# A change to a kernel

A Trainium2 kernel in raw Bass for eight cores. Each change is traced through the code before it is run; then its result is given, and at the end why.

## The inputs

The reference program's inputs, by name, type and shape, before any split over the cores:

~~~text
L0_attn_x: float32 [2, 2048, 256]
L0_attn_wq: float32 [256, 256]
L0_attn_bq: float32 [256]
L0_attn_wu: float32 [256, 256]
L0_attn_bu: float32 [256]
L0_ffn_ln_gamma: float32 [256]
L0_ffn_ln_beta: float32 [256]
L0_ffn_fc1_q: int32 [256, 1024]
L0_ffn_fc1_scales: float32 [2, 1024]
L0_ffn_fc1_bias: float32 [1024]
L0_ffn_fc2_q: int32 [1024, 256]
L0_ffn_fc2_scales: float32 [8, 256]
L0_ffn_fc2_bias: float32 [256]
~~~

## The kernel

This version passes the check below. Parts that the changes do not touch are left out, as marked.

~~~python
from contextlib import ExitStack
import numpy as np
import concourse.bass as bass
import concourse.mybir as mybir
F32 = mybir.dt.float32
F32R = mybir.dt.float32r
I32 = mybir.dt.int32
ALU = mybir.AluOpType
ACT = mybir.ActivationFunctionType
AX = mybir.AxisListType
NCORES = 8
P = 128
EMB = 256
HD = 16
CH = EMB // HD
ROWS = 512
GROUPS = ROWS // P
EH = EMB // P
PLACES = CH // EH
F = 1024
FC = F // P
EPS = 1e-5
SCALE = float(EMB) ** -0.5
BOUND_LIMIT = 60.0
EXACT_INTEGER = 4096.0
LARGEST_EXP = 85.0
RSQRT_GUESS = float(0x5F3759DF + 0x40000000 - 0x00400000)
QT = 512
QS = P * CH // QT
VW = 32
K_ROWS = 4 * HD
COPIES = P // K_ROWS
LATER = GROUPS - 1
WARM = (34, 6, 6, 18)
HIDDEN_STEPS = 6
REST_STEPS = 10
RING = 6
SCORE_SLOTS = 3
CHUNKS = GROUPS * CH
HALVES = 2 * CHUNKS
NEWTON = 3
TURN_X, PROJECT_Q, ROWS_Q, TURN_H, TOP, FC1, FC2 = 0, 2, 4, 6, 8, 9, 9 + EH * FC
SIDE = FC2 + EH * FC
PROJECT_FROM = 4
FIRST_SIDE = 2
FULL_PERIODS = range(1, 14)
def pe_order():
    steps, half, t = [(range(0, SCORE_SLOTS), False, range(0), False)], SCORE_SLOTS, 0
    for period in range(-(-CHUNKS // 3)):
        full = period in FULL_PERIODS
        for halves, before, chunks, behind in ((2, full, 1, True), (3, full, 2, False), (1, False, 0, not full)):
            steps.append((range(half, min(half + halves, HALVES)), before, range(t, min(t + chunks, CHUNKS)), behind))
            half, t = steps[-1][0].stop, steps[-1][2].stop
    return steps
STEPS = pe_order()
def side_order():
    places, unit, projected = {}, 0, 0
    for i, (halves, before, chunks, behind) in enumerate(STEPS):
        for behind_chunks, wanted, weighed in ((False, before, chunks.start), (True, behind, chunks.stop)):
            g, c = divmod(weighed - 1, CH)
            if not wanted or weighed <= FIRST_SIDE or weighed - 1 >= CHUNKS - 1 or (c < 1 and g) or c > CH - 2:
                continue
            if projected < g and c >= PROJECT_FROM:
                places[i, behind_chunks] = ("project", projected), weighed - 1, halves.stop - 1
                projected += 1
            elif unit < SIDE:
                places[i, behind_chunks] = unit, weighed - 1, halves.stop - 1
                unit += 1
    assert unit == SIDE and projected == GROUPS - 1
    return places
SIDE_PLACES = side_order()
SIDE_AT = {unit: weighed for unit, weighed, _ in SIDE_PLACES.values() if unit in range(SIDE)}
SCORED_AT = {unit: half for unit, _, half in SIDE_PLACES.values()}
ORDER_OF_SIDES = [unit for unit, _, _ in SIDE_PLACES.values()]
SIDES_BEFORE_PROJECT = [ORDER_OF_SIDES.index(("project", g)) - g for g in range(GROUPS - 1)]
HEAD_OF_SIDE = [(SIDE_AT[n] - 1) // CH for n in range(SIDE)]
WEIGHED_BEFORE = {n: chunks.start for halves, _, chunks, _ in STEPS for n in halves}
for n in range(RING, HALVES):
    assert (n - RING) // 2 < WEIGHED_BEFORE[n]
def build_program():
    nc = bass.Bass("TRN2", target_bir_lowering=False, num_devices=NCORES)
    def dram(name, shape, dt=F32, kind="ExternalInput"):
        return nc.dram_tensor(name, shape, dt, kind=kind).ap()
    n_columns = 5 * EH + FC + FC * EH + EH * FC
    x_rows = dram("x_rows", [GROUPS, P, EMB])
    x_cols = dram("x_cols", [EH, P, ROWS])
    wq_t = dram("wq_t", [P, EH, EMB])
    wu_t = dram("wu_t", [P, EH, EMB])
    fc1_q = dram("fc1_q", [P, EH * F], I32)
    fc2_q = dram("fc2_q", [P, FC * EMB], I32)
    columns = dram("columns", [P, n_columns])
    bq_row = dram("bq_row", [1, EMB])
    out_cols = dram("out_cols", [EH, P, ROWS], kind="ExternalOutput")
    with ExitStack() as ctx:
        def sb(name, shape, dt=F32):
            return ctx.enter_context(nc.sbuf_tensor(name, shape, dt))
        def sem(name):
            return ctx.enter_context(nc.semaphore(name))
        with ExitStack() as early:
            w1_again = early.enter_context(nc.sbuf_tensor("w1_again", [P, EH * F], I32))
            w2_again = early.enter_context(nc.sbuf_tensor("w2_again", [P, FC * EMB], I32))
            w_lo = early.enter_context(nc.sbuf_tensor("w_lo", [P, FC * EMB], F32R))
            w1_int = early.enter_context(nc.sbuf_tensor("w1_int", [P, EH * F], I32))
            w2_int = early.enter_context(nc.sbuf_tensor("w2_int", [P, FC * EMB], I32))
            key_rows = early.enter_context(nc.sbuf_tensor("key_rows", [P, CH, 2 * COPIES, 2, HD], F32R))
            query_rows = early.enter_context(nc.sbuf_tensor("query_rows", [P, CH, 2, 2, HD], F32R))
            q0_hi = early.enter_context(nc.sbuf_tensor("q0_hi", [P, CH, HD], F32R))
            q0_lo = early.enter_context(nc.sbuf_tensor("q0_lo", [P, CH, HD], F32R))
        ring = sb("ring", [P, RING, 2 * QT])
        y_hi = sb("y_hi", [P, FC, ROWS], F32R)
        y_lo = sb("y_lo", [P, FC, ROWS], F32R)
        keys = sb("keys", [P, GROUPS, CH, P], F32R)
        queries = sb("queries", [P, GROUPS, PLACES, P], F32R)
        values = sb("values", [P, GROUPS, CH, VW])
        x_in = sb("x_in", [P, GROUPS, EMB])
        xT = sb("xT", [P, EH, ROWS])
        xn = sb("xn", [P, GROUPS, EMB])
        hn = sb("hn", [P, GROUPS, EMB])
        xnT = sb("xnT", [P, EH, ROWS])
        hT = sb("hT", [P, EH, ROWS])
        hT_hi = sb("hT_hi", [P, EH, ROWS], F32R)
        hT_lo = sb("hT_lo", [P, EH, ROWS], F32R)
        wq_sb = sb("wq_sb", [P, EH, EMB])
        wu_sb = sb("wu_sb", [P, EH, EMB])
        w1_hi = sb("w1_hi", [P, EH * F], F32R)
        w2_hi = sb("w2_hi", [P, FC * EMB], F32R)
        cols = sb("cols", [P, n_columns])
        bq_sb = sb("bq_sb", [1, EMB])
        q_hi = sb("q_hi", [P, LATER, EH, P], F32R)
        q_lo = sb("q_lo", [P, LATER, EH, P], F32R)
        q_cols = sb("q_cols", [P, LATER, EH, P])
        own_diag = sb("own_diag", [P, LATER, P])
        q_sq = sb("q_sq", [P, GROUPS, EMB])
        y_pre = sb("y_pre", [P, 3, ROWS])
        u = sb("u", [P, EH, ROWS])
        b2_half = sb("b2_half", [P, EH])
        s2_quarter = sb("s2_quarter", [P, EH, FC])
        ident = sb("ident", [P, P])
        ones = sb("ones", [P, P])
        ones_r = sb("ones_r", [2, P], F32R)
        warm_exp = sb("warm_exp", [P, 1])
        stats = sb("stats", [P, GROUPS, 6])
        ln_mv = sb("ln_mv", [P, GROUPS, 2])
        ln_half = sb("ln_half", [P, GROUPS])
        ln_rstd = sb("ln_rstd", [P, GROUPS])
        ln_tmp = sb("ln_tmp", [P, GROUPS])
        length2 = sb("length2", [P, GROUPS, CH])
        own_top = sb("own_top", [P, GROUPS])
        head_top = sb("head_top", [P, GROUPS])
        shift = sb("shift", [P, GROUPS])
        w_top = sb("w_top", [P, 2])
        excess = sb("excess", [P, 3])
        excess_top = sb("excess_top", [P, 1])
        excess_all = sb("excess_all", [1, 1])
        wide = sb("wide", [1, 1], I32)
        rden = sb("rden", [P, QT // VW])
        res = sb("res", [P, 2, EH, P])
        acc_T = sb("acc_T", [P, QT])
        attn = sb("attn", [P, EH, P])
        attn_T = sb("attn_T", [P, EH, P])
        y_tanh = [x_in[:, 2 * b:2 * b + 2, :].rearrange("p g e -> p (g e)") for b in range(2)]
        y = [xn[:, 2 * b:2 * b + 2, :].rearrange("p g e -> p (g e)") for b in range(2)]
        s_cols = hT[:, :, :].rearrange("p h n -> p (h n)").rearrange("p (g h n) -> p g h n", h=EH, n=P)
        half_max = q_hi[:, 0, 0, :].bitcast(F32).rearrange("p (t h) -> p t h", h=2)
        row_max = q_hi[:, 0, 1, 0:CHUNKS].bitcast(F32)
        neg = q_hi[0:CHUNKS, 1, 0, :].bitcast(F32)
        neg_hi = q_lo[0:CHUNKS, 0, 0, :]
        neg_lo = q_lo[0:CHUNKS, 0, 1, :]
        gate = hn[:, :, :].rearrange("p g e -> p (g e)").rearrange("p (h n) -> p h n", h=EH)
        gate_den = q_sq[:, :, :].rearrange("p g e -> p (g e)").rearrange("p (h n) -> p h n", h=EH)
        at = 0
        def column(n):
            nonlocal at
            at += n
            return cols[:, at - n:at]
        bq_c, bu_c, gamma_c, beta_c, b2_c = (column(EH) for _ in range(5))
        b1_c = column(FC)
        s1_c = column(FC * EH).rearrange("p (f k) -> p f k", k=EH)
        s2_c = column(EH * FC)
        scores_ps = ctx.enter_context(nc.psum_tensor("scores", [P, SCORE_SLOTS * 2 * QT], F32))
        accs_ps = ctx.enter_context(nc.psum_tensor("accs", [P, 2 * QT], F32))
        score_ps = [scores_ps[:, i * 2 * QT:(i + 1) * 2 * QT] for i in range(SCORE_SLOTS)]
        acc_ps = [accs_ps[:, 0:QT], accs_ps[:, QT:2 * QT]]
        bank = [scores_ps[:, i * QT:(i + 1) * QT] for i in range(2 * SCORE_SLOTS)]
        x_loaded = [sem(f"x_loaded{g}") for g in range(GROUPS)]
        wq_loaded = sem("wq_loaded")
        cols_loaded = sem("cols_loaded")
        w_loaded = [sem("w1_loaded"), sem("w2_loaded")]
        late_loaded = sem("late_loaded")
        bq_loaded = sem("bq_loaded")
        ident_ready = sem("ident_ready")
        ones_ready = sem("ones_ready")
        ones_r_ready = sem("ones_r_ready")
        value_ones_ready = sem("value_ones_ready")
        ln_step = [sem("ln_first_step"), sem("ln_rest_step"), sem("ln_h_step")]
        xn_ready = [sem("xn_first_ready"), sem("xn_rest_ready")]
        hn_ready = sem("hn_ready")
        x0_turned = sem("x0_turned")
        xnT_ready = [sem("xnT_first_ready"), sem("xnT_rest_ready")]
        q0_in_psum = sem("q0_in_psum")
        q0_hi_ready = sem("q0_hi_ready")
        q0_lo_ready = sem("q0_lo_ready")
        key_hi_spread = sem("key_hi_spread")
        key_lo_spread = sem("key_lo_spread")
        query_hi_spread = sem("query_hi_spread")
        query_lo_spread = sem("query_lo_spread")
        query_bank_turned = sem("query_bank_turned")
        key_bank_turned = sem("key_bank_turned")
        queries0_ready = sem("queries0_ready")
        keys0_ready = sem("keys0_ready")
        q_cols_ready = sem("q_cols_ready")
        q_hi_ready = sem("q_hi_ready")
        q_lo_ready = sem("q_lo_ready")
        stacked = [None] + [sem(f"stacked{g}") for g in range(1, GROUPS)]
        q_sq_ready = sem("q_sq_ready")
        values_ready = sem("values_ready")
        length2_ready = sem("length2_ready")
        own_top_ready = sem("own_top_ready")
        own_diag_ready = sem("own_diag_ready")
        tops_in_psum = sem("tops_in_psum")
        head_top_ready = sem("head_top_ready")
        shift_ready = sem("shift_ready")
        neg_ready = sem("neg_ready")
        neg_whole_ready = sem("neg_whole_ready")
        shift_stacked = sem("shift_stacked")
        hT_hi_ready = sem("hT_hi_ready")
        hT_lo_ready = sem("hT_lo_ready")
        w_hi_ready = sem("w_hi_ready")
        w_lo_ready = sem("w_lo_ready")
        side_in_psum = sem("side_in_psum")
        side_free = sem("side_free")
        y_tanh_ready = sem("y_tanh_ready")
        y_ready = sem("y_ready")
        y_hi_ready = sem("y_hi_ready")
        y_lo_ready = sem("y_lo_ready")
        halves_ready = sem("halves_ready")
        u_seeded = sem("u_seeded")
        clamped_ready = sem("clamped_ready")
        exp_u_ready = sem("exp_u_ready")
        gate_den_ready = sem("gate_den_ready")
        gate_rec_ready = sem("gate_rec_ready")
        gate_ready = sem("gate_ready")
        excess_ready = sem("excess_ready")
        check_in_psum = sem("check_in_psum")
        wide_ready = sem("wide_ready")
        scored = sem("scored")
        exped = sem("exped")
        pv_done = sem("pv_done")
        acc_turned = sem("acc_turned")
        rden_ready = sem("rden_ready")
        attn_ready = sem("attn_ready")
        attn_T_ready = sem("attn_T_ready")
        s_in_psum = sem("s_in_psum")
        s_saved = sem("s_saved")
        gated = sem("gated")
        res_ready = sem("res_ready")
# ... lines 257 to 263 left out
        PARTS = [slice(0, 1), slice(1, GROUPS)]
        def rows_of(g):
            return slice(g * P, (g + 1) * P)
        def rows_of_part(n):
            return slice(PARTS[n].start * P, PARTS[n].stop * P)
        def side_count(again, n):
            return SIDE + n - FC1 + 1 if again else n + 1
        def group_count(again, g):
            return again * GROUPS + g
        def shift_rows(g):
            return (y_hi if g < 2 else y_lo)[0:2, (g % 2) * FC // 2:(g % 2 + 1) * FC // 2, :]\
                .rearrange("r f n -> r (f n)").rearrange("r (c b n) -> r b c n", b=COPIES, n=P)
        STACKS = 2 * COPIES * 4
        def s_place(g, h):
            return acc_ps[g % 2][:, h * P:(h + 1) * P] if g < GROUPS - 1 else bank[h][:, 0:P]
# ... lines 279 to 282 left out
        def _(sp):
# ... lines 284 to 293 left out
            def stack(g, part, key_place, query_place):
                flat = part[:, g - 1, :, :].bitcast(F32)
                for copy in range(COPIES):
                    for place in key_place:
                        start = copy * K_ROWS + place * HD
                        sp.dma_start(keys[start:start + HD, g, :, :].bitcast(F32)
                                     .rearrange("d (c h) n -> d c (h n)", h=EH),
                                     flat.rearrange("p h n -> p (h n)")).then_inc(stacked[g], 16)
                    for place in query_place:
                        start = copy * K_ROWS + place * HD
                        sp.dma_start(queries[start:start + HD, g, :, :].bitcast(F32), flat[:, copy, :])\
                            .then_inc(stacked[g], 16)
# ... lines 306 to 310 left out
            def store(again):
                for g in range(GROUPS):
                    if g < GROUPS - 1:
                        sp.wait_ge(res_ready, again * (GROUPS - 1) + g + 1)
                    else:
                        sp.wait_ge(last_res_ready, EH * (again + 1))
                    sp.dma_start(out_cols[:, :, rows_of(g)].rearrange("h p n -> p h n"), res[:, g % 2, :, :])\
                        .then_inc(stored[g % 2], 16)
            def stack_shift(row, tile):
                for half, shifts in enumerate((y_hi, y_lo)):
                    sp.dma_start(shifts[row:row + 1, :, :].bitcast(F32).rearrange("p f n -> p (f n)"),
                                 tile[half * CHUNKS // 2:(half + 1) * CHUNKS // 2, :].bitcast(F32)).then_inc(shift_stacked, 16)
            store(0)
            sp.wait_ge(wide_ready, 1)
# ... lines 325 to 337 left out
        def _(pool):
# ... lines 339 to 346 left out
            def square(g):
                pool.wait_ge(values_ready, g + 1)
                pool.tensor_tensor(q_sq[:, g, :].rearrange("p (c d) -> p c d", d=HD), values[:, g, :, 0:HD],
                                   values[:, g, :, 0:HD], ALU.mult).then_inc(q_sq_ready, 1)
            def round_weights(n):
                pool.wait_ge(w_loaded[n], 16)
                pool.tensor_scalar((w1_hi, w2_hi)[n][:, :], (w1_int, w2_int)[n][:, :], -128.0, 1.0,
                                   ALU.add, ALU.mult).then_inc(w_hi_ready, 1)
# ... lines 355 to 358 left out
            def split_q(h):
                pool.wait_ge(q_cols_ready, h + 1)
                pool.tensor_scalar(q_hi[:, :, h, :], q_cols[:, :, h, :], 1.0, 0.0, ALU.mult, ALU.add).then_inc(q_hi_ready, 1)
                pool.wait_ge(q_hi_ready, h + 1)
                pool.tensor_tensor(q_lo[:, :, h, :], q_cols[:, :, h, :], q_hi[:, :, h, :].bitcast(F32), ALU.subtract)\
                    .then_inc(q_lo_ready, 1)
# ... lines 365 to 369 left out
            for h in range(EH):
                pool.wait_ge(side_free, side_count(0, TURN_H + h))
                pool.tensor_scalar(hT_hi[:, h, :], hT[:, h, :], 1.0, 0.0, ALU.mult, ALU.add).then_inc(hT_hi_ready, 1)
                pool.wait_ge(hT_hi_ready, h + 1)
# ... lines 374 to 392 left out
            def finish(again):
                for g in range(GROUPS - 1):
                    n = group_count(again, g)
                    pool.wait_ge(s_saved, EH * (n + 1))
                    if again * 2 + g >= 2:
                        pool.wait_ge(stored[g % 2], 16 * (again * 2 + g // 2))
                    pool.tensor_tensor(res[:, g % 2, :, :], s_cols[:, g, :, :], gate[:, :, rows_of(g)], ALU.mult)\
                        .then_inc(gated, 1)
                    pool.wait_ge(gated, again * (GROUPS - 1) + g + 1)
                    pool.tensor_tensor(res[:, g % 2, :, :], res[:, g % 2, :, :], xT[:, :, rows_of(g)], ALU.add)\
                        .then_inc(res_ready, 1)
# ... lines 404 to 414 left out
        def _(act):
# ... lines 416 to 430 left out
            def tanh(again, f):
                n = again * FC + f
                act.wait_ge(side_free, side_count(again, FC1 + EH * f + EH - 1))
                if n >= 2:
                    act.wait_ge(y_ready, n - 1)
                act.activation(y_tanh[f % 2], y_pre[:, f % 3, :], ACT.Tanh, scale=0.5).then_inc(y_tanh_ready, 1)
            def exp_u(again, h):
                act.wait_ge(clamped_ready, again * EH + h + 1)
                act.activation(gate_den[:, h, :], gate_den[:, h, :], ACT.Exp, scale=-1.0).then_inc(exp_u_ready, 1)
            def exponential(again, n):
                g = n // (2 * CH)
                if not again and n % (2 * CH) == 0:
                    act.wait_ge(shift_ready, min(g, 1) + 1)
                act.wait_ge(scored, again * HALVES + n + 1)
                act.activation(ring[:, n % RING, :], score_ps[n % SCORE_SLOTS], ACT.Exp,
                               bias=0.0 if again else shift[:, g:g + 1], scale=SCALE).then_inc(exped, 1)
            for n in range(HALVES):
                exponential(0, n)
                for f in range(FC):
# ... lines 450 to 456 left out
            with act.If(is_wide):
                for f in range(FC):
                    tanh(1, f)
                for h in range(EH):
                    exp_u(1, h)
                for n in range(HALVES):
                    exponential(1, n)
        @block.vector
        def _(dve):
            def layer_norm(src, dst, groups, step, loaded, done):
                count = 0
                def link(ins):
                    nonlocal count
                    count += 1
                    ins.then_inc(step, 1)
# ... lines 472 to 508 left out
            def save_values(g, source):
                return dve.tensor_copy(values[:, g, :, 0:HD].rearrange("p (c h) d -> p h c d", h=EH),
                                       source.rearrange("p (h d c) -> p h c d", h=EH, d=HD))
            def lengths(g):
                dve.wait_ge(q_sq_ready, g + 1)
                dve.tensor_reduce(length2[:, g, :], q_sq[:, g, :].rearrange("p (c d) -> p c d", d=HD), AX.X, ALU.add)\
                    .then_inc(length2_ready, 1)
            def own_tops(first, last):
                dve.wait_ge(length2_ready, last)
                dve.tensor_reduce(own_top[:, first:last], length2[:, first:last, :], AX.X, ALU.max).then_inc(own_top_ready, 1)
                dve.wait_ge(own_top_ready, min(first, 1) + 1)
                for g in range(first, last):
                    dve.tensor_scalar(own_diag[:, max(g - 1, 0), :], ident[:, :], own_top[:, g:g + 1], None, ALU.mult)\
                        .then_inc(own_diag_ready, 1)
            def head_shifts(first, last, source):
                dve.tensor_reduce(head_top[:, first:last], source.rearrange("p (g n) -> p g n", n=P), AX.X, ALU.max)\
                    .then_inc(head_top_ready, 1)
                dve.wait_ge(head_top_ready, min(first, 1) + 1)
                dve.tensor_scalar(shift[:, first:last], head_top[:, first:last], -SCALE, None, ALU.mult)\
                    .then_inc(shift_ready, 1)
# ... lines 529 to 547 left out
            def save_keys0(i):
                dve.wait_ge(key_bank_turned, i + 1)
                dve.tensor_copy(keys[:, 0, i * 4:(i + 1) * 4, :].rearrange("p c n -> p (c n)"), key_bank[i])\
                    .then_inc(keys0_ready, 1)
# ... lines 552 to 565 left out
            def bank_of(again, n):
                return acc_ps[1 if again else (HEAD_OF_SIDE[n] + 1) % 2]
            def turn_h(h):
                n = TURN_H + h
                dve.wait_ge(side_in_psum, n + 1)
                dve.tensor_scalar(hT[:, h, :], bank_of(0, n), gamma_c[:, h:h + 1], beta_c[:, h:h + 1],
                                  ALU.mult, ALU.add).then_inc(side_free, 1)
            def fc1_sum(again, f, k):
                n, m = FC1 + EH * f + k, again * FC + f
                dve.wait_ge(side_in_psum, side_count(again, n))
                pre = y_pre[:, f % 3, :]
                if k == 0:
                    if m >= 3:
                        dve.wait_ge(y_ready, m - 2)
                    dve.tensor_scalar(pre, bank_of(again, n), s1_c[:, f, 0:1], b1_c[:, f:f + 1], ALU.mult, ALU.add)\
                        .then_inc(side_free, 1)
                else:
                    dve.wait_ge(side_free, side_count(again, n - 1))
                    dve.scalar_tensor_tensor(out=pre, in0=bank_of(again, n), scalar=s1_c[:, f, 1:2], in1=pre,
                                             op0=ALU.mult, op1=ALU.add).then_inc(side_free, 1)
            def hidden(again, f):
                m = again * FC + f
                dve.wait_ge(y_tanh_ready, m + 1)
                if m >= 2:
                    dve.wait_ge(y_lo_ready, m - 1)
                dve.scalar_tensor_tensor(out=y[f % 2], in0=y_tanh[f % 2], scalar=1.0, in1=y_pre[:, f % 3, :],
                                         op0=ALU.add, op1=ALU.mult).then_inc(y_ready, 1)
            def seed_u(again):
                dve.wait_ge(halves_ready, 2)
                dve.wait_ge(xnT_ready[0], 1)
                dve.wait_ge(xnT_ready[1], EH)
                for h in range(EH):
                    dve.tensor_scalar(u[:, h, :], xnT[:, h, :], b2_half[:, h:h + 1], None, ALU.add).then_inc(u_seeded, 1)
            def add_z(again, h, f):
                n = FC2 + FC * h + f
                dve.wait_ge(side_in_psum, side_count(again, n))
                if f == 0:
                    dve.wait_ge(u_seeded, EH * (again + 1))
                else:
                    dve.wait_ge(side_free, side_count(again, n - 1))
                dve.scalar_tensor_tensor(out=u[:, h, :], in0=bank_of(again, n), scalar=s2_quarter[:, h, f:f + 1],
                                         in1=u[:, h, :], op0=ALU.mult, op1=ALU.add).then_inc(side_free, 1)
            def clamp_u(again, h):
                dve.wait_ge(side_free, side_count(again, FC2 + FC * (h + 1) - 1))
                dve.tensor_scalar(gate_den[:, h, :], u[:, h, :], LARGEST_EXP, -LARGEST_EXP, ALU.min, ALU.max)\
                    .then_inc(clamped_ready, 1)
            def gate_reciprocal(again, h, g):
                dve.wait_ge(gate_den_ready, again * EH + h + 1)
                dve.reciprocal(gate[:, h, rows_of(g)], gate_den[:, h, rows_of(g)]).then_inc(gate_rec_ready, 1)
# ... lines 615 to 642 left out
            def save_s(again, g):
# ... lines 644 to 651 left out
                for h in range(EH):
                    dve.wait_ge(s_in_psum, EH * n + h + 1)
                    s_part, bias = s_place(g, h), bu_c[:, h:h + 1]
                    if g < GROUPS - 1:
                        dve.tensor_scalar(s_cols[:, g, h, :], s_part, bias, None, ALU.add).then_inc(s_saved, 1)
                    else:
                        dve.scalar_tensor_tensor(out=s_cols[:, g, h, :], in0=s_part, scalar=bias, in1=gate[:, h, rows_of(g)],
                                                 op0=ALU.add, op1=ALU.mult).then_inc(s_saved, 1)
                if g == GROUPS - 1:
                    for h in range(EH):
                        dve.wait_ge(s_saved, EH * n + h + 1)
                        dve.tensor_tensor(res[:, g % 2, h, :], s_cols[:, g, h, :], xT[:, h, rows_of(g)], ALU.add)\
                            .then_inc(last_res_ready, 1)
            def excesses(part):
                if part < 2:
                    dve.wait_ge(w_hi_ready, part + 1)
                    dve.tensor_reduce(w_top[:, part:part + 1], (w1_hi, w2_hi)[part][:, :].bitcast(F32), AX.X, ALU.max,
                                      apply_absolute_value=True).then_inc(excess_ready, 1)
                    return
                dve.wait_ge(length2_ready, GROUPS)
# ... lines 672 to 678 left out
            def side(n):
                if n < PROJECT_Q:
# ... lines 681 to 683 left out
                    dve.wait_ge(xnT_ready[1], h + 1)
                    dve.sem_inc(side_free, 1)
                elif n < ROWS_Q:
                    h = n - PROJECT_Q
# ... lines 688 to 690 left out
                    dve.wait_ge(q_cols_ready, h + 1)
                    dve.sem_inc(side_free, 1)
                elif n < TURN_H:
                    groups = (1, 2) if n == ROWS_Q else (3,)
# ... lines 695 to 697 left out
                    dve.wait_ge(values_ready, groups[-1] + 1)
                    dve.sem_inc(side_free, 1)
                elif n < TOP:
                    turn_h(n - TURN_H)
# ... lines 702 to 705 left out
                elif n == TOP:
                    dve.wait_ge(side_in_psum, n + 1)
                    head_shifts(1, GROUPS, bank_of(0, n)[:, 0:LATER * P])
                    dve.wait_ge(shift_ready, 2)
                    dve.sem_inc(side_free, 1)
                elif n < FC2:
                    fc1_sum(0, *divmod(n - FC1, EH))
# ... lines 713 to 724 left out
                if n >= FC2 and (n - FC2 + 1) % FC == 0:
                    clamp_u(0, (n - FC2) // FC)
            def side_at(i, behind):
                if (i, behind) in SIDE_PLACES:
                    what = SIDE_PLACES[i, behind][0]
                    if what in range(SIDE):
                        side(what)
                    else:
                        save_s(0, what[1])
            for i, (_, _, chunks, _) in enumerate(STEPS):
                side_at(i, False)
                for t in chunks:
                    g, c = divmod(t, CH)
                    if c == CH - 1 and g < GROUPS - 1:
# ... lines 739 to 743 left out
                    for q in range(GROUPS):
                        if t == SIDE_AT[FC2 + FC] + 2 + q:
                            gate_reciprocal(0, 0, q)
                        if t == SIDE_AT[SIDE - 1] + 2:
                            gate_reciprocal(0, 1, q)
                side_at(i, True)
            normalise(0, GROUPS - 1)
            dve.wait_ge(check_in_psum, 1)
# ... lines 752 to 757 left out
            with dve.If(is_wide):
                def rest_of_weights(n):
                    dve.wait_ge(w_loaded[n], 32)
                    dve.scalar_tensor_tensor(out=w_lo[:, :], in0=(w1_again, w2_again)[n][:, :], scalar=-128.0,
                                             in1=(w1_hi, w2_hi)[n][:, :].bitcast(F32), op0=ALU.add, op1=ALU.subtract)\
                        .then_inc(w_lo_ready, 1)
# ... lines 764 to 774 left out
                for h in range(EH):
                    for g in range(GROUPS):
                        gate_reciprocal(1, h, g)
                for t in range(CHUNKS):
                    for h in range(2):
                        dve.wait_ge(rowmax_scored, 2 * t + h + 1)
                        dve.tensor_reduce(half_max[:, t, h:h + 1], score_ps[h][:, :], AX.X, ALU.max)\
                            .then_inc(rowmax_reduced, 1)
                dve.wait_ge(rowmax_reduced, 2 * CHUNKS)
                dve.tensor_reduce(row_max[:, :], half_max[:, :, :], AX.X, ALU.max).then_inc(row_max_ready, 1)
                dve.wait_ge(row_max_turned, 1)
                dve.tensor_scalar(neg_hi[:, :], score_ps[2][0:CHUNKS, 0:P], -1.0, None, ALU.mult).then_inc(neg_ready, 1)
                dve.tensor_scalar(neg[:, :], score_ps[2][0:CHUNKS, 0:P], -1.0, None, ALU.mult).then_inc(row_max_turned, 1)
                dve.wait_ge(row_max_turned, 2)
                dve.wait_ge(neg_ready, 1)
# ... lines 790 to 794 left out
        def _(pe):
            def turn_q(g, place):
                for h in range(EH):
                    mm = pe.transpose(place[:, h * P:(h + 1) * P], q_cols[:, g - 1, h, :], ident[:, :])
                return mm
            def keep_warm(place, times):
                for _ in range(times):
                    pe.transpose(place[:, 0:P], ident[:, :], ident[:, :])
            def turn_queries0(i):
                for c in range(4 * i, 4 * i + 4):
                    mm = pe.transpose(query_bank[i][:, (c % 4) * P:(c % 4 + 1) * P], query_rows[:, 2 * c:2 * c + 2, :, :, :]
                                      .bitcast(F32).rearrange("p c l r d -> p (c l r d)"), ident[:, :])
                mm.then_inc(query_bank_turned, 1)
            def turn_keys0(i):
                for t in range(4 * i, 4 * i + 4):
                    mm = pe.transpose(key_bank[i][:, (t % 4) * P:(t % 4 + 1) * P], key_rows[:, t, :, :, :].bitcast(F32)
                                      .rearrange("p r l d -> p (r l d)"), ident[:, :])
                mm.then_inc(key_bank_turned, 1)
            def head_tops(first, last, place):
                mm = pe.matmul(place, ones[:, :], own_diag[:, 0:last - first, :].rearrange("p g n -> p (g n)"),
                               start=True, stop=True)
                return mm
            pe.wait_ge(ident_ready, 2)
            keep_warm(accs_ps, WARM[0])
            pe.wait_ge(xn_ready[0], 1)
            for h in range(EH):
                mm = pe.transpose(x0_ps[:, h * P:(h + 1) * P], xn[:, 0, h * P:(h + 1) * P], ident[:, :])
            mm.then_inc(x0_turned, 1)
            pe.wait_ge(ones_ready, 1)
            pe.wait_ge(bq_loaded, 16)
            pe.matmul(q0_ps, ones[0:1, :], bq_sb[:, :], start=True, stop=False)
            keep_warm(accs_ps, WARM[1])
            pe.wait_ge(wq_loaded, 16)
            pe.wait_ge(xnT_ready[0], 1)
            for k in range(EH):
                mm = pe.matmul(q0_ps, xnT[:, k, rows_of(0)], wq_sb[:, k, :], start=False, stop=(k == EH - 1))
            mm.then_inc(q0_in_psum, 1)
            keep_warm(accs_ps, WARM[2])
            pe.wait_ge(key_hi_spread, 1)
            pe.wait_ge(key_lo_spread, 1)
            turn_keys0(0)
            pe.wait_ge(query_hi_spread, 1)
            pe.wait_ge(query_lo_spread, 1)
            turn_queries0(0)
            turn_queries0(1)
            pe.wait_ge(own_diag_ready, 1)
            head_tops(0, 1, top0_ps).then_inc(tops_in_psum, 1)
            turn_keys0(1)
            def side(again, n):
                place = acc_ps[1 if again else (HEAD_OF_SIDE[n] + 1) % 2]
                done = side_count(again, n)
                if not again and HEAD_OF_SIDE[n]:
                    g = HEAD_OF_SIDE[n]
                    if HEAD_OF_SIDE[n - 1] < g:
                        pe.wait_ge(acc_turned, EH * g)
                    if n == SIDES_BEFORE_PROJECT[g - 1]:
                        pe.wait_ge(s_saved, EH * g)
                def side_is_free():
                    if n:
                        pe.wait_ge(side_free, done - 1)
                if again:
                    w1, w2 = [w_lo, w_lo, w1_hi, w1_hi], [w_lo, w_lo, w2_hi, w2_hi]
                    parts = [1, 0, 1, 0]
                else:
                    w1, w2, parts = [w1_hi] * 2, [w2_hi] * 2, [1, 0]
                if n < PROJECT_Q:
                    h = n - TURN_X
                    if n == 0:
                        pe.wait_ge(keys0_ready, 4)
                    pe.wait_ge(xn_ready[1], LATER)
                    side_is_free()
                    for i in range(LATER):
                        mm = pe.transpose(place[:, i * P:(i + 1) * P], xn[:, 1 + i, h * P:(h + 1) * P], ident[:, :])
                elif n < ROWS_Q:
                    h = n - PROJECT_Q
                    pe.wait_ge(xnT_ready[1], EH)
                    side_is_free()
                    for k in range(EH):
                        mm = pe.matmul(place[:, 0:LATER * P], wq_sb[:, k, h * P:(h + 1) * P], xnT[:, k, rows_of_part(1)],
                                       start=(k == 0), stop=(k == EH - 1))
                elif n < TURN_H:
                    pe.wait_ge(q_cols_ready, EH)
                    side_is_free()
                    for i, g in enumerate((1, 2) if n == ROWS_Q else (3,)):
                        mm = turn_q(g, place[:, i * EMB:(i + 1) * EMB])
                elif n < TOP:
                    h = n - TURN_H
                    pe.wait_ge(hn_ready, GROUPS)
                    side_is_free()
                    for g in range(GROUPS):
                        mm = pe.transpose(place[:, g * P:(g + 1) * P], hn[:, g, h * P:(h + 1) * P], ident[:, :])
                elif n == TOP:
                    pe.wait_ge(own_diag_ready, GROUPS)
                    side_is_free()
                    mm = head_tops(1, GROUPS, place[:, 0:LATER * P])
                elif n < FC2:
                    f, k = divmod(n - FC1, EH)
                    if n == FC1:
                        pe.wait_ge(hT_hi_ready, EH)
                        pe.wait_ge(hT_lo_ready, EH)
                        pe.wait_ge(w_hi_ready, 1)
                    side_is_free()
                    for i, (w, lo) in enumerate(zip(w1, parts)):
                        mm = pe.matmul(place, w[:, k * F + f * P:k * F + (f + 1) * P], (hT_hi, hT_lo)[lo][:, k, :],
                                       start=(i == 0), stop=(i == len(parts) - 1))
                else:
                    h, f = divmod(n - FC2, FC)
                    if n == FC2:
                        pe.wait_ge(w_hi_ready, 2)
                    pe.wait_ge(y_hi_ready, again * FC + f + 1)
                    pe.wait_ge(y_lo_ready, again * FC + f + 1)
                    side_is_free()
                    for i, (w, lo) in enumerate(zip(w2, parts)):
                        mm = pe.matmul(place, w[:, f * EMB + h * P:f * EMB + (h + 1) * P], (y_hi, y_lo)[lo][:, f, :],
                                       start=(i == 0), stop=(i == len(parts) - 1))
                mm.then_inc(side_in_psum, 1)
            def score(target, t, h, shifted):
                g, c = divmod(t, CH)
                for b in range(COPIES):
                    half = slice(b * K_ROWS, (b + 1) * K_ROWS)
                    mm = pe.matmul(target[:, b * QT:(b + 1) * QT], keys[half, g, c, :],
                                   queries[half, g, 4 * h:4 * h + 4, :].rearrange("p c n -> p (c n)"),
                                   start=True, stop=not shifted)
                if shifted:
                    for b in range(COPIES):
                        mm = pe.matmul(target[:, b * QT:(b + 1) * QT], ones_r[:, :], shift_rows(g)[:, b, 4 * h:4 * h + 4, :],
                                       start=False, stop=True)
                return mm
            def score_half(again, n):
                t, h = divmod(n, 2)
                g, c = divmod(t, CH)
                if not again and g == 0:
                    if c % 4 == 0 and h == 0:
                        pe.wait_ge(keys0_ready, c // 4 + 1)
                    if t == 0:
                        pe.wait_ge(queries0_ready, h + 1)
                    if n == 1:
                        pe.wait_ge(head_top_ready, 1)
                elif not again and c == 0 and h == 0:
                    pe.wait_ge(stacked[g], 16 * STACKS)
                if n >= SCORE_SLOTS:
                    pe.wait_ge(exped, again * HALVES + n - SCORE_SLOTS + 1)
                score(score_ps[n % SCORE_SLOTS], t, h, again).then_inc(scored, 1)
            def weigh(again, t):
                g, c = divmod(t, CH)
                if c == 0:
                    if not again:
                        pe.wait_ge(values_ready, g + 1)
                        if g == 0:
                            pe.wait_ge(value_ones_ready, 1)
                            pe.wait_ge(keys0_ready, CH // 4)
                        pe.wait_ge(side_free, len([n for n in SIDE_AT if SIDE_AT[n] <= t]))
                    n = group_count(again, g)
                    if n >= 2:
                        pe.wait_ge(s_saved, EH * (n - 1))
                pe.wait_ge(exped, again * HALVES + 2 * t + 2)
                for q in range(QS):
                    mm = pe.matmul(acc_ps[g % 2][q * VW:(q + 1) * VW, :], values[:, g, c, :],
                                   ring[:, (2 * t + q // 2) % RING, q % 2 * QT:(q % 2 + 1) * QT], start=(c == 0), stop=(c == CH - 1),
                                   skip_group_check=True)
                if c == CH - 1:
                    mm.then_inc(pv_done, 1)
            def project(again, g):
                pe.wait_ge(late_loaded, 32)
                n = group_count(again, g)
                if g < GROUPS - 1:
                    if not again:
                        pe.wait_ge(side_free, SIDES_BEFORE_PROJECT[g])
                    pe.wait_ge(attn_T_ready, EH * (n + 1))
                    for h in range(EH):
                        for k in range(EH):
                            mm = pe.matmul(s_place(g, h), wu_sb[:, k, h * P:(h + 1) * P], attn_T[:, k, :],
                                           start=(k == 0), stop=(k == EH - 1))
                    mm.then_inc(s_in_psum, EH)
                else:
                    for k in range(EH):
                        pe.wait_ge(attn_T_ready, EH * n + k + 1)
                        for h in range(EH):
                            mm = pe.matmul(s_place(g, h), wu_sb[:, k, h * P:(h + 1) * P], attn_T[:, k, :],
                                           start=(k == 0), stop=(k == EH - 1))
                            if k == EH - 1:
                                mm.then_inc(s_in_psum, 1)
            def side_at(again, i, behind):
                if (i, behind) in SIDE_PLACES:
                    what = SIDE_PLACES[i, behind][0]
                    if what not in range(SIDE):
                        project(again, what[1])
                    elif not again:
                        side(again, what)
            def attention(again):
                for i, (halves, _, chunks, _) in enumerate(STEPS):
                    for n in halves:
                        score_half(again, n)
                        if n == 1 and not again:
                            turn_keys0(2)
                            pe.wait_ge(keys0_ready, 2)
                            turn_keys0(3)
                    side_at(again, i, False)
                    for t in chunks:
                        weigh(again, t)
                    side_at(again, i, True)
                if not again:
                    pe.wait_ge(excess_ready, 6)
                    pe.transpose(acc_ps[0][0:1, 0:P], excess_top[:, :], ident[:, :]).then_inc(check_in_psum, 1)
                keep_warm(score_ps[2], WARM[3])
                project(again, GROUPS - 1)
            attention(0)
            pe.wait_ge(wide_ready, 1)
            is_wide = pe.value_load(wide[0:1, 0:1])
            with pe.If(is_wide):
                pe.wait_ge(s_saved, EH * GROUPS)
                pe.wait_ge(w_lo_ready, 1)
                for n in range(FC1, FC2):
                    side(1, n)
                pe.wait_ge(w_lo_ready, 2)
                for n in range(FC2, SIDE):
                    side(1, n)
                for t in range(CHUNKS):
                    for h in range(2):
                        if t:
                            pe.wait_ge(rowmax_reduced, 2 * t + h - 1)
                        score(score_ps[h], t, h, False).then_inc(rowmax_scored, 1)
                pe.wait_ge(row_max_ready, 1)
                pe.transpose(score_ps[2][0:CHUNKS, 0:P], row_max[:, :], ident[:, :]).then_inc(row_max_turned, 1)
                pe.wait_ge(ones_r_ready, 1)
                pe.wait_ge(shift_stacked, 16 * 4)
                pe.wait_ge(side_free, side_count(1, SIDE - 1))
                attention(1)
    return nc
def kernel(L0_attn_x, L0_attn_wq, L0_attn_bq, L0_attn_wu, L0_attn_bu, L0_ffn_ln_gamma, L0_ffn_ln_beta,
           L0_ffn_fc1_q, L0_ffn_fc1_scales, L0_ffn_fc1_bias, L0_ffn_fc2_q, L0_ffn_fc2_scales, L0_ffn_fc2_bias):
    from concourse.bass_utils import run_bass_kernel_spmd
    def halves(a):
        return np.asarray(a).reshape(-1, P).T
    def by_place(a):
        a = np.asarray(a)
        return a.reshape(a.shape[:-1] + (EH, PLACES, HD)).swapaxes(-1, -2).reshape(a.shape)
    shape = L0_attn_x.shape
    x = np.asarray(L0_attn_x).reshape(NCORES, ROWS, EMB)
    wq_t = by_place(np.asarray(L0_attn_wq).T).reshape(EH, P, EMB).transpose(1, 0, 2)
    wu_t = np.asarray(L0_attn_wu).T.reshape(EH, 2, EH, 2, HD, EMB).transpose(1, 0, 3, 4, 2, 5).reshape(P, EH, EMB)
    fc1_q = np.asarray(L0_ffn_fc1_q).reshape(EH, P, F).transpose(1, 0, 2).reshape(P, EH * F)
    fc2_q = np.asarray(L0_ffn_fc2_q).reshape(FC, P, EMB).transpose(1, 0, 2).reshape(P, FC * EMB)
    s1 = np.asarray(L0_ffn_fc1_scales).reshape(EH, FC, P).transpose(2, 1, 0).reshape(P, FC * EH)
    s2 = np.asarray(L0_ffn_fc2_scales).reshape(FC, EH, P).transpose(2, 1, 0).reshape(P, EH * FC)
    columns = np.concatenate([halves(by_place(L0_attn_bq)), halves(L0_attn_bu), halves(L0_ffn_ln_gamma),
                              halves(L0_ffn_ln_beta), halves(L0_ffn_fc2_bias), halves(L0_ffn_fc1_bias), s1, s2], axis=1)
    shared = {"wq_t": wq_t, "wu_t": wu_t, "fc1_q": fc1_q, "fc2_q": fc2_q, "columns": columns,
              "bq_row": by_place(L0_attn_bq).reshape(1, EMB)}
    shared = {name: np.ascontiguousarray(a) for name, a in shared.items()}
    in_maps = []
    for core in range(NCORES):
        in_maps.append({"x_rows": np.ascontiguousarray(x[core].reshape(GROUPS, P, EMB)),
                        "x_cols": np.ascontiguousarray(x[core].T.reshape(EH, P, ROWS)), **shared})
    nc = build_program()
    done = run_bass_kernel_spmd(nc, in_maps, core_ids=list(range(NCORES)))
    rows = [done.results[core]["out_cols"].reshape(EMB, ROWS).T for core in range(NCORES)]
    return np.ascontiguousarray(np.concatenate(rows, axis=0).reshape(shape))
~~~

## The check

Each version is built for the chip and then run in the instruction-level simulator with its race detector on. The run must end, and the outputs must be finite and agree with the reference within bounds. A version can fail by a data race, a semaphore race, a deadlock, NaN or inf, wrong values, a read of memory that it has not written, or a refusal by the build. The simulator fills memory that was never written with NaN and refuses most reads of bytes that still belong to an earlier tile.

## Change 1, to the kernel above

~~~diff
--- before.py
+++ after.py
@@ -43,14 +43,10 @@
 SIDE = FC2 + EH * FC
 PROJECT_FROM = 4
 FIRST_SIDE = 2
-FULL_PERIODS = range(1, 14)
 def pe_order():
-    steps, half, t = [(range(0, SCORE_SLOTS), False, range(0), False)], SCORE_SLOTS, 0
-    for period in range(-(-CHUNKS // 3)):
-        full = period in FULL_PERIODS
-        for halves, before, chunks, behind in ((2, full, 1, True), (3, full, 2, False), (1, False, 0, not full)):
-            steps.append((range(half, min(half + halves, HALVES)), before, range(t, min(t + chunks, CHUNKS)), behind))
-            half, t = steps[-1][0].stop, steps[-1][2].stop
+    steps = [(range(0, 2), False, range(0), False)]
+    for t in range(CHUNKS):
+        steps.append((range(min(2 * t + 2, HALVES), min(2 * t + 4, HALVES)), True, range(t, t + 1), False))
     return steps
 STEPS = pe_order()
 def side_order():
~~~

### Trace

1. The diff has two parts.
   - It drops `FULL_PERIODS`.
   - It rewrites `pe_order()`: step 0 holds halves 0 and 1, and step t+1 holds halves 2t+2 and 2t+3, then a `before` place, then chunk t, with no `behind` place. The derived tables change: `SIDE_PLACES`, `SIDE_AT`, `SCORED_AT`, `ORDER_OF_SIDES`, `SIDES_BEFORE_PROJECT`, `HEAD_OF_SIDE`, `WEIGHED_BEFORE`. No buffer or semaphore is added.

2. Does `side_order()` still place everything? CHUNKS = 64, HALVES = 128, FC2 = 25, SIDE = 41. The place before chunk t tests `divmod(t - 1, 16)`.
   - Group 0 accepts t = 3..15, units 0..12.
   - Group 1 accepts t = 18..31: units 13..15, project 0 at t = 21, units 16..25.
   - Group 2: units 26..28, project 1 at t = 37, units 29..38.
   - Group 3: units 39 and 40 at t = 50 and 51, project 2 at t = 53.

   That gives 41 units and 3 projects, so the assertion holds. The last step has an empty halves range, and its chunk is 63.

3. Can an exponential overwrite a ring slot still being weighed? For n = 2t+2 or 2t+3 the assertion needs `(n - RING) // 2 < WEIGHED_BEFORE[n]`, at most t-2 < t. Half 6 follows weigh 1 and needs weigh 0; half 127 follows weigh 61 and needs weigh 60. The Trainium skill's TensorE page says matmuls complete in program order, so `scored` covers the earlier weigh.

4. Does the start change order? Halves 0 and 1, `turn_keys0(2)`, `turn_keys0(3)`, half 2, half 3 keep their sequence. Half 3 waits `exped` 1 for score slot 0. Weigh 0 now precedes half 4, but needs only `exped` 2, `values_ready`, `value_ones_ready` and `keys0_ready` 4. No cycle appears.

5. Do group changes protect the accumulator banks? At t = 16, `len([n for n in SIDE_AT if SIDE_AT[n] <= t])` is 13, all issued by t = 15. At t = 32 it is 26; at t = 48 it is 39. Units 13, 26 and 39 meet `pe.wait_ge(acc_turned, EH * g)`. Group 1's bank, used by the earlier sides, is thus free before its weigh.

6. Do projects and sides share a bank safely? `SIDES_BEFORE_PROJECT` is 16, 29, 41. Units 16 and 29 wait for `s_saved` 2 and 4. Unit 41 does not exist, so no side waits for `s_saved` 6. Project 2 itself waits for `side_free` 41, which closes reads of the preceding sides.

7. What later touches project 2's bank, `acc_ps[0]`? The check transpose does, after `pe.wait_ge(excess_ready, 6)`. Under the old order, unit 40 came after project 2 (old `SIDE_AT[40]` = 54), and its wait for `s_saved` 6 covered the read. Now the cover is only that the excess increments follow `save_s(0, 2)` on VectorE, at step 53. The calls to `excesses` are left out, so their place against step 53 is open. VectorE's queue is FIFO, but an excess finished before step 53 would not order this read.

8. Can shifts or stacked rows deadlock? `TOP`, unit 8, is placed before weigh 11, after halves 24 and 25. Half 32 is scored only at step t = 15, and exponential 32 needs `shift_ready` 2 from unit 8. Units 2 to 5, which feed `stacked[1]`, come still earlier.

9. Can tanh and VectorE wait on each other? Exact ScalarE placement and the `hidden` calls are left out. `SCORED_AT` is 2t+3, and PE issues that step's side directly after that half. One unit per chunk replaces two units at one chunk in places. Five units apart inside a group now gives at least 10 halves, so tanh likely keeps room there.

10. Does the gate reciprocal block? Unit 32 has `SCORED_AT` 85. Reciprocal 0 starts at t = `SIDE_AT[33] + 2` = 43. With VectorE held there, PE can still issue side 35 and score through half 93, leaving eight halves for `exp_u(0, 0)`. Its exact slot is unseen. The last reciprocals are at t = 52, with no units following, so PE continues.

11. Does the second attention hold? It uses the same steps, `project(1, g)`, and skips units. Bank reuse waits on `s_saved` with n >= 2, and scores wait on `exped`. The first three halves follow `shift_stacked` 64.

12. Printed dependencies close. The riskiest access is the check transpose into `acc_ps[0]`, whose line is `pe.wait_ge(excess_ready, 6)`; only an unseen early placement of `excesses` would open it. The forecast is a pass, with a data race as the main remaining risk.

Verdict before the run: it passes the check (chance of passing: 77 in 100).

### Result

The version failed with a data race.

~~~text
PsumBankConflict: PSUM bank conflict (core 0): PE WRITE(accs) and the earlier DVE READ(accs) both use PSUM bank 6, partitions 0-31, and nothing orders them: the earlier instruction is DVE instruction #187 and engine PE is only synchronized with DVE instructions through #181.
Prior Instruction I-1301 : DVE TensorScalarPtr out=[dt.float32@hT_set+640:[[1024, 128], [1, 128]]] in=[dt.float32@accs_set+128:[[1024, 128], [1, 128]], dt.float32@cols_set+3:[[50, 128], [1, 1]]] op0=AluOpType.add reverse0=False op1=AluOpType.bypass reverse1=False apply_transpose=False is_tensor_scalar_addr=False is_scalar_tensor_tensor=False is_tensor_tensor_scan=False negate_second_output=False  update:S[s_saved]++1
Current Instruction I-2867 :  PE Matmult out=[dt.float32@accs_set:[[1024, 1], [1, 128]]] in=[dt.float32@ident_set:[[128, 128], [1, 128]], dt.float32@excess_top_set:[[1, 128], [1, 1]]] start_tensor_calc=True stop_tensor_calc=True is_transpose=True tile_size=(128, 32) tile_position=(0, 0)  update:S[check_in_psum]++1
~~~

## Trying a fix

Step 7 found this fault. The DVE read at `accs_set+128` writes `hT_set+640`, which is `s_cols` group 2, half 1: the sixth `s_saved`. The check transpose (`check_in_psum`) waits only for `excess_ready` 6, and no later side waits for `s_saved` 6. It must wait itself.

~~~diff
--- before.py
+++ after.py
@@ -992,4 +992,5 @@
                 if not again:
                     pe.wait_ge(excess_ready, 6)
+                    pe.wait_ge(s_saved, EH * (GROUPS - 1))
                     pe.transpose(acc_ps[0][0:1, 0:P], excess_top[:, :], ident[:, :]).then_inc(check_in_psum, 1)
                 keep_warm(score_ps[2], WARM[3])
~~~

The wait for `s_saved` 6 orders both reads of project 2 before the transpose into bank 6. Project 2 has then been issued, and increments 7 and 8 come only after `project(0, 3)`, behind this wait, so neither a deadlock nor an uncounted increment should follow. The new order keeps every other printed bank wait. What remains is a second fault in left-out lines that this message hid; that risk is modest. Chance of passing: 88 in 100.

The patched version passed the check.

The pass confirms that the added wait closes the reported pair, and the check found no second fault; the patched version was not run on a chip. The patch cures the fault with one wait and keeps the new order whole, giving up only a check transpose that may run before the sixth save. "It must wait itself" is too strong: any PE wait for `s_saved` 6 between `project(0, 2)` and that transpose would do, such as before the last `weigh`.

## Why change 1 failed

The Trainium skill's PSUM page decides the case: guard by bank and quadrant, even for disjoint columns. Before the change, project 2 came before unit 40, so `SIDES_BEFORE_PROJECT[2]` was 40 and unit 40 waited for the save; now it is 41, which no unit has. On a chip, accesses that overlap in time raise an error and return wrong data; whether these would overlap was not tested.

The trace in hindsight. Step 7 found the exact pair and the lost wait, then left it open. Step 12 opened with "Printed dependencies close", although step 7 had left this read with no printed wait on its own counter, and then set the risk aside: "only an unseen early placement of `excesses` would open it". That took the order of another counter as cover, and no printed line says that the sixth excess follows `save_s(0, 2)` on VectorE.

The lines left out of the loop kept the matter open before the run; the message settles it. The printed code leaned against the assumption. After the loop come `normalise(0, GROUPS - 1)` and directly `dve.wait_ge(check_in_psum, 1)`, so no excess call stands visibly between them. Any call made from `side` runs no later than unit 40, before chunk 51, while `save_s(0, 2)` runs before chunk 53.

The recounted placements, 16, 29 and 41, and the ring figures are right. The "step 53" of step 7 is off by one: by step 1's numbering, the place before chunk 53 is in step 54. Step 8 says that units 2 to 5 feed `stacked[1]`. In the printed code `stack` copies a part of the split queries, and `split_q` takes those from `q_cols`, which units 2 and 3 supply; units 4 and 5 read `q_cols` and supply `values`. That slip does not change its finding. The patched version passed, so the risks that steps 8 to 11 weighed did not show as faults in that run.

To carry over. When a change to an issue order moves the last unit that waits for a bank's reads, list every later access to that bank by another engine and find a wait that orders it after those reads. A wait on the reader's own counter shows this directly. A wait on another counter from the same engine covers the read only if its increment is shown to come after the read.
